# Pacing and staging buffers of the gate/up weight split across the first token pass and the attention phase

A Trainium2 kernel in raw Bass, reviewed for correctness before it was run.

## The reference

~~~python
import numpy as np
import jax
import jax.numpy as jnp
def _softmax(x, axis=-1):
    return jax.nn.softmax(x, axis=axis)
def _gelu(x):
    return jax.nn.gelu(x, approximate=True)
def _silu(x):
    return jax.nn.silu(x)
def _sigmoid(x):
    return jax.nn.sigmoid(x)
def _layernorm(x, axis=-1, eps=1e-05):
    m = jnp.mean(x, axis=axis, keepdims=True)
    v = jnp.var(x, axis=axis, keepdims=True)
    return (x - m) / jnp.sqrt(v + eps)
def _scatter_add(tgt, idx, src, axis=0):
    return tgt.at[idx].add(src)
def _segment_sum(src, seg, n):
    return jax.ops.segment_sum(src, seg, n)
kernel_name = 'mk_adaln_d1_jaxref_r4_5f8761'
def setup_inputs(seed: int=0):
    np.random.seed(seed)
    _w = jnp.asarray
    def _L0_attn_setup():
        import jax, jax.numpy as jnp
        import numpy as np
        D_MODEL = 256
        N_HEADS = 32
        HEAD_DIM = D_MODEL // N_HEADS
        EPS = 1e-05
        key = jax.random.key(seed)
        ks = jax.random.split(key, 6)
        B, S = (2, 512)
        scale = 1.0 / np.sqrt(D_MODEL)
        return {'x': jax.random.normal(ks[0], (B, S, D_MODEL), dtype=jnp.float32), 'Wqkv_w': jax.random.normal(ks[1], (3 * D_MODEL, D_MODEL), dtype=jnp.float32) * scale, 'Wqkv_b': jax.random.normal(ks[2], (3 * D_MODEL,), dtype=jnp.float32) * 0.01, 'gn_w': jnp.ones((D_MODEL,), dtype=jnp.float32), 'gn_b': jnp.zeros((D_MODEL,), dtype=jnp.float32), 'out_w': jax.random.normal(ks[3], (D_MODEL, D_MODEL), dtype=jnp.float32) * scale, 'out_b': jax.random.normal(ks[4], (D_MODEL,), dtype=jnp.float32) * 0.01}
    _L0_attn_in = _L0_attn_setup()
    def _L0_ffn_setup():
        import jax, jax.numpy as jnp
        import numpy as np
        E, K, H, F, R = (8, 2, 256, 512, 64)
        B, S = (2, 512)
        key = jax.random.key(seed)
        k0, k1, k2, k3, k4 = jax.random.split(key, 5)
        return {'hidden_states': jax.random.normal(k0, (B, S, H), dtype=jnp.float32), 'W_A': jax.random.normal(k1, (E, R, H), dtype=jnp.float32) * 0.02, 'W_B': jax.random.normal(k2, (E, F, R), dtype=jnp.float32) * 0.02, 'W_up': jax.random.normal(k3, (E, F, H), dtype=jnp.float32) * 0.02, 'W_down': jax.random.normal(k4, (E, H, F), dtype=jnp.float32) * 0.02}
    _L0_ffn_in = _L0_ffn_setup()
    _L0_c = _w((lambda *s: np.random.randn(*s).astype(np.float32) * 0.05)(4, 256))
    _L0_wmod = _w((lambda *s: np.random.randn(*s).astype(np.float32) * 0.05)(256, 6 * 256) * 256 ** (-0.5))
    _d = {'L0_attn_x': _L0_attn_in['x'], 'L0_attn_Wqkv_w': _L0_attn_in['Wqkv_w'], 'L0_attn_Wqkv_b': _L0_attn_in['Wqkv_b'], 'L0_attn_gn_w': _L0_attn_in['gn_w'], 'L0_attn_gn_b': _L0_attn_in['gn_b'], 'L0_attn_out_w': _L0_attn_in['out_w'], 'L0_attn_out_b': _L0_attn_in['out_b'], 'L0_ffn_W_A': _L0_ffn_in['W_A'], 'L0_ffn_W_B': _L0_ffn_in['W_B'], 'L0_ffn_W_up': _L0_ffn_in['W_up'], 'L0_ffn_W_down': _L0_ffn_in['W_down'], 'L0_c': _L0_c, 'L0_wmod': _L0_wmod}
    _x0 = _d['L0_attn_x']
    _d['L0_attn_x'] = jax.random.normal(jax.random.fold_in(jax.random.key(seed), 1), (4, 1024, 256), dtype=_x0.dtype)
    del _x0
    return _d
def reference(L0_attn_x, L0_attn_Wqkv_w, L0_attn_Wqkv_b, L0_attn_gn_w, L0_attn_gn_b, L0_attn_out_w, L0_attn_out_b, L0_ffn_W_A, L0_ffn_W_B, L0_ffn_W_up, L0_ffn_W_down, L0_c, L0_wmod):
    def _L0_attn_ref(x, Wqkv_w, Wqkv_b, gn_w, gn_b, out_w, out_b):
        import jax, jax.numpy as jnp
        import numpy as np
        D_MODEL = 256
        N_HEADS = 32
        HEAD_DIM = D_MODEL // N_HEADS
        EPS = 1e-05
        B, S, Dm = x.shape
        H, Dh = (N_HEADS, HEAD_DIM)
        qkv = x @ Wqkv_w.T + Wqkv_b
        qkv = qkv.reshape(B, S, 3, H, Dh)
        q, k, v = (qkv[:, :, 0], qkv[:, :, 1], qkv[:, :, 2])
        a = jnp.einsum('bthd,bshd->bhts', q, k)
        ctx = jnp.einsum('bhts,bshd->bthd', a, v)
        g = ctx.transpose(0, 2, 3, 1)
        mean = g.mean(axis=(2, 3), keepdims=True)
        var = ((g - mean) ** 2).mean(axis=(2, 3), keepdims=True)
        gh = (g - mean) * jax.lax.rsqrt(var + EPS)
        gh = gh * gn_w.reshape(H, Dh, 1) + gn_b.reshape(H, Dh, 1)
        ctx = gh.transpose(0, 3, 1, 2).reshape(B, S, Dm)
        return ctx @ out_w.T + out_b
    def _L0_ffn_ref(hidden_states, W_A, W_B, W_up, W_down):
        import jax, jax.numpy as jnp
        import numpy as np
        E, K, H, F, R = (8, 2, 256, 512, 64)
        B, S = (2, 512)
        orig_shape = hidden_states.shape
        x = hidden_states.reshape(-1, orig_shape[-1])
        num_experts = W_A.shape[0]
        gate_hidden = jnp.einsum('nh,erh->ner', x, W_A)
        scores = jnp.sqrt(jnp.sum(gate_hidden * gate_hidden, axis=-1))
        topk_scores, topk_idx = jax.lax.top_k(scores, K)
        topk_w = jax.nn.softmax(topk_scores, axis=-1)
        w_full = jnp.sum(jax.nn.one_hot(topk_idx, num_experts, dtype=topk_w.dtype) * topk_w[..., None], axis=1)
        g = jnp.einsum('ner,efr->nef', gate_hidden, W_B)
        up = jnp.einsum('nh,efh->nef', x, W_up)
        y = jnp.einsum('nef,ehf->neh', jax.nn.silu(g) * up, W_down)
        out = jnp.einsum('neh,ne->nh', y, w_full)
        return out.reshape(orig_shape)
    x = L0_attn_x
    mod = (_silu(L0_c) @ L0_wmod).reshape(L0_c.shape[0], 6, 1, -1)
    sa, ca, ga, sb, cb, gb = (mod[:, 0], mod[:, 1], mod[:, 2], mod[:, 3], mod[:, 4], mod[:, 5])
    ga = (2 * (ga >= 0) - 1) * jnp.maximum(jnp.abs(ga), 0.25)
    gb = (2 * (gb >= 0) - 1) * jnp.maximum(jnp.abs(gb), 0.25)
    h = _layernorm(x, axis=-1) * (1 + ca) + sa
    x = x + ga * _L0_attn_ref(h, L0_attn_Wqkv_w, L0_attn_Wqkv_b, L0_attn_gn_w, L0_attn_gn_b, L0_attn_out_w, L0_attn_out_b)
    h = _layernorm(x, axis=-1) * (1 + cb) + sb
    x = x + gb * _L0_ffn_ref(h, L0_ffn_W_A, L0_ffn_W_B, L0_ffn_W_up, L0_ffn_W_down)
    return x
_drawn_inputs = setup_inputs
def setup_inputs(seed=0):
    import zlib
    import numpy as np
    out = dict(_drawn_inputs(seed))
    spreads = {'L0_attn_gn_w': (1.0, 0.2), 'L0_attn_gn_b': (0.0, 0.32)}
    factors = {'L0_attn_Wqkv_b': 8.0,
     'L0_attn_out_b': 8.0,
     'L0_ffn_W_A': 8.0,
     'L0_ffn_W_B': 8.0,
     'L0_ffn_W_up': 8.0,
     'L0_ffn_W_down': 8.0}
    for name, (base, spread) in spreads.items():
        noise = np.random.default_rng([zlib.crc32(name.encode()), seed]).standard_normal(out[name].shape)
        drawn = base * np.exp(spread * noise) if base else spread * noise
        out[name] = jnp.asarray(drawn.astype(out[name].dtype))
    for name, factor in factors.items():
        out[name] = (out[name] * factor).astype(out[name].dtype)
    return out
~~~

## The kernel before

This version passed the check below.

Parts that the change does not touch are left out, as marked.

~~~python
from contextlib import ExitStack
import concourse.bass as bass
from concourse import mybir
P = 128
ALU = mybir.AluOpType
ACT = mybir.ActivationFunctionType
F32 = mybir.dt.float32
F32R = mybir.dt.float32r
I32 = mybir.dt.int32
U32 = mybir.dt.uint32
AX_X = mybir.AxisListType.X
BATCH, SEQ, D = 4, 1024, 256
HEADS = 32
HEAD = D // HEADS
EXPERTS, TOPK, RANK, FF = 8, 2, 64, 512
EPS = 1e-5
GATE_MIN = 0.25
HC = D // P
FC = FF // P
TB = SEQ // P
TILES = BATCH * TB
TOKENS = BATCH * SEQ
ETILES = (TOPK * TOKENS + EXPERTS * (P - 1)) // P
XBUFS = 4
X1BUFS = 8
HALF = (FF + RANK) // 2
UA_W = EXPERTS * HC * 2 * HALF
B_W = EXPERTS * FF
G_W = UA_W + B_W
D_W = EXPERTS * FC * D
G_CHUNKS = TILES
G_CHUNK = G_W // G_CHUNKS
G_EVERY = 2
G_FIRST = TILES // G_EVERY
D_CHUNK = D_W // TILES
GBUFS = 4
MVBUFS = 4
E_LAG = 3
LOG_P = P.bit_length() - 1
OUT_LAG = E_LAG + 2
EARLY = TILES - TB
GROUP = 4
GROUPS = TOPK * TILES // GROUP
TABLE_BUFS = 4
ROWBUFS = 4
POOL_CONSTS = 8
ZEROS_SET = 4
STAT_MU, STAT_SQ, STAT_SCALE, STAT_SHIFT = 2, 8, 10, 12
ROUTE_CONSTS = 6
class Region:
    def __init__(self, nc, base, end):
        self.nc, self.at, self.end = nc, base, end
    def take(self, name, shape, dt=F32):
        size = 4
        for n in shape[1:]:
            size *= n
        t = self.nc.alloc_sbuf_tensor_at(name, shape, dt, offset=self.at)
        self.at += -(-size // 64) * 64
        assert self.at <= self.end, (name, self.at, self.end)
        return t
    def rewind(self, at):
        self.at = at
def build(nc, x, c_t, wmod, wqkv_t, wq, bq_cols, bkv_row, gn_cols, wo_t, out_b, wg, wd, out):
    h2_dram = nc.dram_tensor("h2_rows", [TOKENS, 2 * D], F32).ap()
    mod_dram = nc.dram_tensor("mod_rows", [BATCH, 4, D], F32).ap()
    x_v = x.rearrange("b (p k) d -> p b k d", p=P)
    x2_v = out[0:TOKENS, :].rearrange("(b p k) d -> p b k d", b=BATCH, p=P)
    h2_v = h2_dram[:, 0:D].rearrange("(b p k) d -> p b k d", b=BATCH, p=P)
    with ExitStack() as ctx:
        def sem(name):
            return ctx.enter_context(nc.semaphore(name))
        ps = ctx.enter_context(nc.psum_tensor("ps", [P, 8, 512], F32))
        bank = [ps[:, i, :] for i in range(8)]
        base = -(-nc.sbuf_base // 64) * 64
        end = nc.sbuf_usable_end // 64 * 64
        r1 = Region(nc, base, base + 2 * 4 * D_W)
        gram = r1.take("gram", [P, BATCH, HC, D + 1])
        p1 = r1.take("p1", [P, BATCH, HC, D])
        kv = r1.take("kv", [P, BATCH, HC, P])
        a_start = r1.at
        mod_sign = r1.take("mod_sign", [BATCH, 2, D])
        mod_abs = r1.take("mod_abs", [BATCH, 2, D])
        brow = r1.take("brow", [BATCH, 2 * D])
        bkv_rows = r1.take("bkv_rows", [BATCH, 2 * D])
        mod_sb = r1.take("mod_sb", [BATCH, 4 * D])
        r1.rewind(a_start)
        a_cn = r1.take("a_cn", [P, BATCH, HC, D])
        a_nc = r1.take("a_nc", [P, BATCH, HC, D])
        bkv = r1.take("bkv", [1, BATCH, 2 * D])
        wqkv_sb = r1.take("wqkv_sb", [P, HC, 3 * D])
        wq_sb = r1.take("wq_sb", [P, HC, D])
        wo_sb = r1.take("wo_sb", [P, HC, D])
        ga_bc = r1.take("ga_bc", [P, BATCH, D])
        c_sb = r1.take("c_sb", [P, HC, BATCH])
        cs_sb = r1.take("cs_sb", [P, HC, BATCH])
        x1_more = r1.take("x1_more", [P, X1BUFS - XBUFS, D])
        r1.rewind(base)
        wd_hi = r1.take("wd_hi", [P, D_W], F32R)
        wd_lo = r1.take("wd_lo", [P, D_W], F32R)
        r2 = Region(nc, base + 2 * 4 * D_W, end)
        wg_hi = r2.take("wg_hi", [P, G_W], F32R)
        wg_lo = r2.take("wg_lo", [P, G_W], F32R)
        ident = r2.take("ident", [P, P])
        ones_col = r2.take("ones_col", [P, 1])
        eps_col = r2.take("eps_col", [P, 1])
        weight = r2.take("weight", [P, TOPK, TILES])
        ssum = r2.take("ssum", [P, TILES, EXPERTS])
        regional = r2.at
        wmod_sb = r2.take("wmod_sb", [P, HC, 6 * D])
        r2.rewind(regional)
        c_mat = r2.take("c_mat", [P, BATCH, HC, D])
        c0_bc = r2.take("c0_bc", [P, BATCH, D])
        rstd1 = r2.take("rstd1", [P, TILES])
        nmr1 = r2.take("nmr1", [P, TILES])
        bn = r2.take("bn", [P, 2, 6])
        mv = r2.take("mv", [P, MVBUFS, 2])
        std = r2.take("std", [P, 2])
        xbuf = r2.take("xbuf", [P, XBUFS, D])
        xhat = r2.take("xhat", [P, 2, D + 1])
        x1_bufs = [xbuf[:, i:i + 1, :] for i in range(XBUFS)] + [x1_more[:, i:i + 1, :] for i in range(X1BUFS - XBUFS)]
        per_pass = r2.at
        stage_g = r2.take("stage_g", [P, GBUFS, G_CHUNK])
        headmask = r2.take("headmask", [P, P])
        headavg = r2.take("headavg", [P, P])
        sc_cols = r2.take("sc_cols", [P, 2 * HC, BATCH])
        bq_c = r2.take("bq_c", [P, HC])
        bq_all = r2.take("bq_all", [P, HC, BATCH])
        gn_c = r2.take("gn_c", [P, 2, HC])
        outb_bc = r2.take("outb_bc", [P, D])
        xs_raw = r2.take("xs_raw", [P, BATCH, HC])
        g12 = r2.take("g12", [P, BATCH, P])
# ... lines 132 to 211 left out
        x1_in = [sem(f"x1_in{i}") for i in range(X1BUFS)]
        wg_in = [sem(f"wg_in{i}") for i in range(GBUFS)]
        bn_done = sem("bn_done")
        mv_done = sem("mv_done")
# ... lines 216 to 312 left out
        def chunk_of(b, k):
            return b * (TB // G_EVERY) + k // G_EVERY, k // G_EVERY % GBUFS
        def up_banks(par):
            return ps[:, 5 * par:5 * par + 2, :]
# ... lines 317 to 326 left out
        UNROLL = 2 * ROWBUFS
        PEEL = ETILES % UNROLL
# ... lines 329 to 343 left out
        def _(sp):
            def first_pass(b, k, have):
# ... lines 346 to 348 left out
                sp.dma_start(x1_bufs[k % X1BUFS], x_v[:, bass.ds(b, 1), k, :]).then_inc(x1_in[k % X1BUFS], 16)
                if k % G_EVERY == 0:
                    n, buf = chunk_of(b, k)
                    if have(GBUFS * G_EVERY):
                        sp.wait_ge(wglo_done, n - GBUFS + 1)
                    sp.dma_start(stage_g[:, buf, :], wg[:, bass.ds(n * G_CHUNK, G_CHUNK)]).then_inc(wg_in[buf], 16)
            def modulation_weights(part):
                w = slice(0, 2 * D) if part == 0 else slice(2 * D, 6 * D)
                sp.dma_start(wmod_sb[:, :, w], wmod[:, :, w]).then_inc(wmod_in, 16)
            def load(dst, src, done):
                return lambda: sp.dma_start(dst[:], src).then_inc(done, 16)
            token_steps(sp, first_pass, 0, 2, {
                3: lambda: modulation_weights(0), 5: load(wqkv_sb, wqkv_t, qkv_in),
                6: load(brow, bkv_row.partition_broadcast(BATCH), qkv_in), 7: load(bq_c, bq_cols, qkv_in),
                8: load(gn_c, gn_cols, attw_in), 9: load(wq_sb, wq, attw_in), 10: load(wo_sb, wo_t, attw_in),
                11: load(outb_bc, out_b.partition_broadcast(P), attw_in), 13: lambda: modulation_weights(1)})
            for n in range(G_FIRST, G_CHUNKS):
                sp.wait_ge(wglo_done, n - GBUFS + 1)
                sp.dma_start(stage_g[:, n % GBUFS, :], wg[:, n * G_CHUNK:(n + 1) * G_CHUNK])\
                  .then_inc(wg_in[n % GBUFS], 16)
            sp.wait_ge(mod_out, 16)
            for b in range(BATCH):
                sp.dma_start(h2_dram[b * SEQ:(b + 1) * SEQ, D:2 * D], mod_dram[b, 3:4, :].to_broadcast([SEQ, D]))\
                  .then_inc(gb_out, 16)
            sp.dma_start(out[TOKENS:TOKENS + P, :], x[0, 0:P, :]).then_inc(pad_out, 16)
            sp.wait_ge(xhat_done, TILES)
            sp.wait_ge(wglo_done, G_CHUNKS)
            sp.dma_start(sb_bc[:], mod_dram[:, 1, :].partition_broadcast(P)).then_inc(sb_in, 16)
            def second_pass(b, k, have):
                t = b * TB + k
                if have(6):
                    bo, ko = back(b, k, 6)
                    sp.wait_ge(d_h2, t - 5)
                    sp.dma_start(h2_v[:, bass.ds(bo, 1), ko, :], h2[:, k % 2:k % 2 + 1, :]).then_inc(h2_out[k % 2], 16)
                if have(4):
                    bo, ko = back(b, k, 4)
                    sp.wait_ge(d_x2, t - 3)
                    sp.dma_start(x2_v[:, bass.ds(bo, 1), ko, :], x2buf[:, k % 2:k % 2 + 1, :]).then_inc(x2_out[k % 2], 16)
                if have(0):
                    sp.dma_start(xbuf[:, k % XBUFS:k % XBUFS + 1, :], x_v[:, bass.ds(b, 1), k, :])\
                      .then_inc(x2_in[k % XBUFS], 16)
                if have(0):
                    if have(2):
                        sp.wait_ge(d_wlo, t - 1)
                    sp.dma_start(stage_d[:, k % 2, :], wd[:, bass.ds(t * D_CHUNK, D_CHUNK)])\
                      .then_inc(wd_in[k % 2], 16)
            token_steps(sp, second_pass, 6)
            for i in range(2):
                sp.wait_ge(e_out[i], 16 * ((ETILES - i + 1) // 2))
                sp.wait_ge(h2_out[i], 16 * (TILES // 2))
            for i in range(2):
                sp.wait_ge(x2_out[i], 16 * (TILES // 2))
            sp.wait_ge(gb_out, 16 * BATCH)
            sp.wait_ge(pad_out, 16)
        @block.scalar
        def _(act):
            act.dma_start(c_sb[:], c_t).then_inc(c_in, 16)
            act.wait_ge(c_in, 16)
            act.activation(cs_sb[:], c_sb[:], ACT.Silu).then_inc(cond_act, 1)
            act.wait_ge(zero_set, ZEROS_SET)
            def split_high(n, buf, uses):
                act.wait_ge(wg_in[buf], 16 * uses)
                act.activation(wg_hi[:, bass.ds(n * G_CHUNK, G_CHUNK)], stage_g[:, buf, :], ACT.Copy)\
                   .then_inc(wghi_done, 1)
            def first_pass(b, k, have):
                t = b * TB + k
                i, o = k % 2, 1 - k % 2
                if have(1):
                    act.wait_ge(mv_done, t)
                    act.activation(std[:, o:o + 1], mv[:, (k - 1) % MVBUFS, 1:2], ACT.Sqrt, bias=eps_col[:, 0:1])\
                       .then_inc(std_done, 1)
                if have(3):
                    act.wait_ge(nmr_done, t - 2)
                    if have(5):
                        act.wait_ge(gram_done, t - 4)
                    act.activation(xhat[:, o, 0:D], x1_bufs[(k - 3) % X1BUFS][:, 0, :], ACT.Identity,
                                   scale=rstd1[:, bass.ds(t - 3, 1)], bias=nmr1[:, bass.ds(t - 3, 1)])\
                       .then_inc(xhat_done, 1)
                if have(0) and k % G_EVERY == 0:
                    n, buf = chunk_of(b, k)
                    split_high(n, buf, b * (TB // G_EVERY // GBUFS) + k // G_EVERY // GBUFS + 1)
            token_steps(act, first_pass, 3, 2)
            act.wait_ge(mod_cols, 2)
            for b in range(0, BATCH, 2):
                act.wait_ge(gram_done, TB * (b + 1))
                for out_, in_ in gram_copies(b):
                    act.activation(out_, in_, ACT.Copy)
                for i, (out_, in_, scale) in enumerate(gram_scalings(b)):
                    ins = act.activation(out_, in_, ACT.Copy, scale=scale)
                ins.then_inc(att_ev["gram_a"], 1)
            for b in range(BATCH):
                act.wait_ge(att_pe["g21"], b + 1)
                act.activation(gram[:, b, 1, 0:P], bank[4 + b][:, 0:P], ACT.Copy, scale=sc_cols[:, HC + 1, b:b + 1])
                act.activation(xs_row[0:1, b, :], bank[4 + b][0:1, P:3 * P], ACT.Copy).then_inc(att_ev["g21"], 1)
            for b in range(BATCH):
                act.wait_ge(att_pe["p1"], b + 1)
                for i in range(HC):
                    ins = act.activation(p1[:, b, i, :], bank[b][:, i * D:(i + 1) * D], ACT.Copy,
                                         scale=sc_cols[:, HC + i, b:b + 1])
                ins.then_inc(att_ev["p1"], 1)
                for n in range(G_FIRST + 2 * b, G_FIRST + 2 * b + 2):
                    split_high(n, n % GBUFS, n // GBUFS + 1)
            act.wait_ge(mod_out, 16)
            act.wait_ge(bkv_in, 16 * BATCH)
            for b in range(BATCH):
                act.wait_ge(att_pe["acn"], b + 1)
                act.activation(a_cn[:, b, :, :], bank[b][:, :].rearrange("p (i d) -> p i d", i=HC), ACT.Copy)\
                   .then_inc(att_ev["acn"], 1)
            for n in range(G_FIRST + 2 * BATCH, G_CHUNKS):
                split_high(n, n % GBUFS, n // GBUFS + 1)
            for b in range(BATCH):
                act.wait_ge(att_pe["cols"], b + 1)
                act.activation(cols[:, b, :], bank[4 + b][:, 0:6], ACT.Copy).then_inc(att_ev["cols"], 1)
            act.wait_ge(stat_pe, 2)
            act.activation(stat[:, 5, :, :], bank[1][:, 0:BATCH * HC].rearrange("p (b j) -> p b j", b=BATCH),
                           ACT.Sqrt, bias=eps_col[:, 0:1]).then_inc(stat_std, 1)
            act.wait_ge(stat_step, STAT_SCALE)
            for b in range(BATCH):
                for j in range(HC):
                    ins = act.activation(a_cn[:, b, j, :], a_cn[:, b, j, :], ACT.Copy, scale=stat[:, 6, b, j:j + 1])
                ins.then_inc(att_ev["scaled"], 1)
            def second_pass(b, k, have):
                t = b * TB + k
                i, o = k % 2, 1 - k % 2
                if have(5):
                    act.wait_ge(d_th, t - 4)
                    if have(7):
                        act.wait_ge(d_gate, t - 6)
                    act.activation(hd_hi[:, o, :, :], bank[2][:, 0:D].rearrange("p (i q) -> p i q", i=HC), ACT.Copy)\
                       .then_inc(d_hi, 1)
                if have(6):
                    act.wait_ge(d_gate, t - 5)
                    act.activation(bank[3 + i][:, :], bank[3 + i][:, :], ACT.Square).then_inc(d_sq, 1)
                if have(3):
                    act.wait_ge(d_mv, t - 2)
                    act.activation(std2[:, o:o + 1], mv2[:, o, 1:2], ACT.Sqrt, bias=eps_col[:, 0:1]).then_inc(d_std, 1)
                if have(0):
                    act.wait_ge(x2_in[k % XBUFS], 16 * (TB // XBUFS * b + k // XBUFS + 1))
                    if have(2):
                        act.wait_ge(d_tx, t - 1)
                    act.activation(xhat[:, i, 0:D], xbuf[:, k % XBUFS, :], ACT.Identity, scale=rstd1[:, bass.ds(t, 1)],
                                   bias=nmr1[:, bass.ds(t, 1)]).then_inc(d_xhat, 1)
                if have(1):
                    act.wait_ge(d_tx, t)
                    if have(2):
                        act.wait_ge(d_c, t - 1)
                    act.activation(xt[:], bank[0][:, 0:D].rearrange("p (i q) -> p i q", i=HC), ACT.Copy)\
                       .then_inc(d_xt, 1)
                if have(0):
                    if not have(1):
                        act.wait_ge(att_ev["c0"], BATCH)
                    act.wait_ge(wd_in[i], 16 * (TB // 2 * b + k // 2 + 1))
                    act.activation(wd_hi[:, bass.ds(t * D_CHUNK, D_CHUNK)], stage_d[:, i, :], ACT.Copy)\
                       .then_inc(d_whi, 1)
            def scores(first, last):
                act.wait_ge(d_sum, last)
                act.activation(ssum[:, first:last, :], ssum[:, first:last, :], ACT.Sqrt).then_inc(scores_done, 1)
            token_steps(act, second_pass, 6, 1, {TILES: lambda: scores(0, EARLY)})
            scores(EARLY, TILES)
            act.wait_ge(diff_done, 1)
            act.activation(weight[:, 1, :], weight[:, 0, :], ACT.Exp).then_inc(exp_done, 1)
            def table_values(g, buf, first, last):
                act.wait_ge(cols_done, g + 1)
                for j in range(GROUP):
                    ins = act.activation(col_values[:, buf, j, 0, :], in_col[:, buf, j, :], ACT.Copy,
                                         scale=values[:, bass.ds(g * GROUP + j, 1)])
                ins.then_inc(col_value_done, 1)
            table_steps(act, table_values)
            def expert_step(s, k, have, taken):
                par = k % 2
                o = 1 - par
                if have(2):
                    act.wait_ge(e_g, s - 1)
                    if have(3):
                        act.wait_ge(e_act, s - 2)
                    act.activation(silu[:], bank[2][:, :], ACT.Silu).then_inc(e_silu, 1)
                if have(0):
                    act.wait_ge(e_th, s + 1)
                    if have(2):
                        act.wait_ge(e_up, s - 1)
                    act.activation(h_hi[:, par, :, :], bank[4][:, 0:D].rearrange("p (i q) -> p i q", i=HC), ACT.Copy)\
                       .then_inc(e_hi, 1)
                if have(2):
                    if not have(3):
                        act.wait_ge(route_done, 3)
                    act.wait_ge(e_rows[(k - 2) % ROWBUFS], 16 * (taken(2, ROWBUFS) + 1))
                    if have(4):
                        act.wait_ge(e_ys, s - 3)
                    act.activation(gate[:, par, :], rows[:, (k - 2) % ROWBUFS, D:2 * D], ACT.Copy,
                                   scale=slot_w[:, bass.ds(s - 2, 1)]).then_inc(e_gate, 1)
                if have(1):
                    act.wait_ge(e_tg, s)
                    if have(3):
                        act.wait_ge(e_g, s - 2)
                    act.activation(gt[:, o, :], bank[4][:, D:D + P], ACT.Copy).then_inc(e_gthi, 1)
                if have(2):
                    act.wait_ge(e_ta, s - 1)
                    if have(3):
                        act.wait_ge(e_y, s - 2)
                    act.activation(act_hi[:], bank[3][:, :].rearrange("p (c q) -> p c q", c=FC), ACT.Copy)\
                       .then_inc(e_ahi, 1)
            expert_steps(act, expert_step, E_LAG)
        @block.tensor
        def _(pe):
# ... lines 553 to 679 left out
            pe.wait_ge(att_ev["c"], BATCH)
            pe.wait_ge(wglo_done, G_CHUNKS)
            def three(out_, hi, lo, w_hi, w_lo, first, last):
                pe.matmul(out_, hi, w_hi, start=first, stop=False)
# ... lines 684 to 760 left out
                    if have(4):
                        pe.wait_ge(e_ys, s - 3)
                    for c in range(FC):
                        w = bass.ds(w_down * (FC * D) + c * D, D)
                        ins = three(bank[7][:, 0:D], act_hi[:, c, :], act_lo[:, c, :], wd_hi[:, w], wd_lo[:, w],
                                    c == 0, c == FC - 1)
                    ins.then_inc(e_y, 1)
                if have(2):
                    pe.wait_ge(e_act, s - 1)
                    for c in range(FC):
                        ins = transpose(bank[3][:, c * P:(c + 1) * P], hidden[:, par, c * P:(c + 1) * P])
                    ins.then_inc(e_ta, 1)
                if have(1):
                    pe.wait_ge(e_ghs, s)
                    if have(0):
                        pe.wait_ge(e_lo, s + 1)
                    transpose(bank[4][:, D:D + P], gh[:, o, :, :].rearrange("p a r -> p (a r)")).then_inc(e_tg, 1)
                if have(0):
                    if not have(1):
                        pe.wait_ge(e_lo, s + 1)
                    for c in range(2):
                        for m in range(HC):
                            if have(1) and c == 1 and m == HC - 1:
                                gate_product()
                            w = bass.ds(w_up * (HC * 2 * HALF) + (m * 2 + c) * HALF, HALF)
                            ins = three(up_banks(par)[:, c, 0:HALF], h_hi[:, par, m, :], h_lo[:, par, m, :],
                                        wg_hi[:, w], wg_lo[:, w], m == 0, m == HC - 1)
                    ins.then_inc(e_up, 1)
                elif have(1):
                    gate_product()
            expert_steps(pe, expert_step, E_LAG, load_experts)
        @block.vector
        def _(dve):
            for n, (t_, v) in enumerate(((eps_col, EPS), (ones_col, 1.0))):
                dve.memset(t_[:], v).then_inc(zero_set, 1)
            for i in range(2):
                dve.memset(xhat[:, i, D:D + 1], 1.0).then_inc(zero_set, 1)
            count = {}
            def then(ins, s):
                count[s.name] = count.get(s.name, 0) + 1
                ins.then_inc(s, 1)
                dve.wait_ge(s, count[s.name])
            def modulation_columns():
                dve.wait_ge(mod_prod, 1)
                v = bank[6][:, 0:2 * HC * BATCH].rearrange("p (q b) -> p q b", b=BATCH)
                dve.tensor_copy(sc_cols[:, 0:HC, :], v[:, 0:HC, :]).then_inc(mod_cols, 1)
                dve.tensor_scalar(sc_cols[:, HC:2 * HC, :], v[:, HC:2 * HC, :], 1.0, None, ALU.add).then_inc(mod_cols, 1)
            def biases():
                dve.wait_ge(qkv_in, 3 * 16)
                dve.wait_ge(bias_prod, 2)
                dve.tensor_tensor(bq_all[:], bank[5][:, 0:HC * BATCH].rearrange("p (j b) -> p j b", b=BATCH),
                                  bq_c[:].unsqueeze(2).to_broadcast([P, HC, BATCH]), ALU.add).then_inc(bias_set, 1)
                dve.tensor_tensor(bkv_rows[:], bank[7][0:BATCH, :], brow[:], ALU.add).then_inc(bias_set, 1)
            def split_low(n, buf):
                dve.wait_ge(wghi_done, n + 1)
                chunk = bass.ds(n * G_CHUNK, G_CHUNK)
                dve.tensor_tensor(wg_lo[:, chunk], stage_g[:, buf, :], wg_hi[:, chunk].bitcast(F32),
                                  ALU.subtract).then_inc(wglo_done, 1)
            def first_pass(b, k, have):
                t = b * TB + k
                i, o = k % 2, 1 - k % 2
                if have(0):
                    dve.wait_ge(x1_in[k % X1BUFS], 16 * (TB // X1BUFS * b + k // X1BUFS + 1))
                    dve.bn_stats(bn[:, i, :], x1_bufs[k % X1BUFS][:, 0, :]).then_inc(bn_done, 1)
                if have(1) and (k - 1) % G_EVERY == 0:
                    split_low(*chunk_of(b, k - 1))
                if have(0):
                    dve.wait_ge(bn_done, t + 1)
                if have(2):
                    dve.wait_ge(rstd_done, t - 1)
                    dve.scalar_tensor_tensor(out=nmr1[:, bass.ds(t - 2, 1)], in0=mv[:, (k - 2) % MVBUFS, 0:1], scalar=-1.0,
                                             in1=rstd1[:, bass.ds(t - 2, 1)], op0=ALU.mult, op1=ALU.mult)\
                       .then_inc(nmr_done, 1)
                if have(0):
                    dve.bn_aggr(mv[:, k % MVBUFS, :], bn[:, i, :]).then_inc(mv_done, 1)
                if have(1):
                    dve.wait_ge(std_done, t)
                    dve.reciprocal(rstd1[:, bass.ds(t - 1, 1)], std[:, o:o + 1]).then_inc(rstd_done, 1)
            token_steps(dve, first_pass, 2, 2, {9: modulation_columns, 15: biases})
            for b in range(1, BATCH, 2):
                dve.wait_ge(gram_done, TB * (b + 1))
                for out_, in_ in gram_copies(b):
                    dve.tensor_copy(out_, in_)
                for out_, in_, scale in gram_scalings(b):
                    ins = dve.tensor_scalar(out_, in_, scale, None, ALU.mult)
                ins.then_inc(att_ev["gram_v"], 1)
            for n in range(4):
                dve.wait_ge(mod_prod, n + 2)
                dve.tensor_copy(mod_sb[:, n * D:(n + 1) * D], bank[n][0:BATCH, 0:D]).then_inc(mod_rows, 1)
            dve.wait_ge(bkv_in, 16 * BATCH)
            for b in range(BATCH):
                dve.wait_ge(att_pe["rv"], b + 1)
                dve.scalar_tensor_tensor(out=rv_row[0:1, b, :], in0=bkv[0:1, b, D:2 * D], scalar=float(SEQ),
                                         in1=bank[4 + b][0:1, 0:D], op0=ALU.mult, op1=ALU.add)\
                   .then_inc(att_ev["rv"], 1)
                for n in range(G_FIRST + 2 * b, G_FIRST + 2 * b + 2):
                    split_low(n, n % GBUFS)
            for b in range(BATCH):
                dve.wait_ge(att_pe["kv"], b + 1)
                dve.tensor_tensor(kv[:, b, :, :], bank[4 + b][:, 0:D].rearrange("p (j q) -> p j q", j=HC),
                                  headmask[:].unsqueeze(1).to_broadcast([P, HC, P]), ALU.mult)\
                   .then_inc(att_ev["kv"], 1)
            dve.wait_ge(mod_out, 16)
            for b in range(BATCH):
                dve.wait_ge(att_pe["anc"], b + 1)
                dve.tensor_copy(a_nc[:, b, :, :], bank[4 + b][:, :].rearrange("p (i d) -> p i d", i=HC))\
                   .then_inc(att_ev["anc"], 1)
            for b in range(BATCH):
                for n in range(G_FIRST + 2 * (BATCH + b), G_FIRST + 2 * (BATCH + b) + 2):
                    split_low(n, n % GBUFS)
                dve.wait_ge(att_pe["prod"], b + 1)
                for i in range(HC):
                    ins = dve.scalar_tensor_tensor(out=p1[:, b, i, :], in0=bank[b][:, i * D:(i + 1) * D],
                                                   scalar=sc_cols[:, HC + i, b:b + 1], in1=a_nc[:, b, i, :],
                                                   op0=ALU.mult, op1=ALU.mult)
                ins.then_inc(att_ev["prod"], 1)
            dve.wait_ge(att_ev["cols"], BATCH)
            a0, axs, sq = cols[:, :, 0:2], cols[:, :, 2:4], cols[:, :, 4:6]
            mean, mu, var, dev, dev2, std_, scale, shift = (stat[:, n, :, :] for n in range(8))
            def spread(col):
                return gn_c[:, col, :].unsqueeze(1).to_broadcast([P, BATCH, HC])
            def heads(n):
                return bank[n][:, 0:BATCH * HC].rearrange("p (b j) -> p b j", b=BATCH)
            dve.wait_ge(attw_in, 4 * 16)
            then(dve.tensor_scalar(mean, axs, 1.0 / SEQ, None, ALU.mult), stat_step)
            then(dve.scalar_tensor_tensor(out=mu, in0=axs, scalar=1.0 / SEQ, in1=a0, op0=ALU.mult, op1=ALU.add), stat_step)
            assert count[stat_step.name] == STAT_MU
            then(dve.tensor_tensor(dev, mean, mean, ALU.mult), stat_step)
            then(dve.scalar_tensor_tensor(out=var, in0=sq, scalar=1.0 / SEQ, in1=dev, op0=ALU.mult, op1=ALU.subtract),
                 stat_step)
            dve.wait_ge(stat_pe, 1)
            then(dve.tensor_tensor(dev, mu, heads(0), ALU.subtract), stat_step)
            then(dve.tensor_tensor(mean, a0, heads(0), ALU.subtract), stat_step)
            then(dve.tensor_tensor(dev, dev, dev, ALU.mult), stat_step)
            then(dve.scalar_tensor_tensor(out=dev2, in0=var, scalar=0.0, in1=dev, op0=ALU.max, op1=ALU.add), stat_step)
            assert count[stat_step.name] == STAT_SQ
            dve.wait_ge(stat_std, 1)
            then(dve.reciprocal(scale, std_), stat_step)
            then(dve.tensor_tensor(scale, scale, spread(0), ALU.mult), stat_step)
            assert count[stat_step.name] == STAT_SCALE
            then(dve.tensor_tensor(shift, mean, scale, ALU.mult), stat_step)
            then(dve.tensor_tensor(shift, shift, spread(1), ALU.add), stat_step)
            assert count[stat_step.name] == STAT_SHIFT
            dve.wait_ge(ga_in, 16)
            for b in range(BATCH):
                dve.wait_ge(att_pe["c"], b + 1)
                for i in range(HC):
                    ins = dve.scalar_tensor_tensor(out=c_mat[:, b, i, :], in0=bank[b][:, i * D:(i + 1) * D],
                                                   scalar=sc_cols[:, HC + i, b:b + 1], in1=ga_bc[:, b, :],
                                                   op0=ALU.mult, op1=ALU.mult)
                ins.then_inc(att_ev["c"], 1)
                dve.wait_ge(att_pe["c0"], b + 1)
                dve.tensor_tensor(c0_bc[:, b, :], bank[4 + b][:, 0:D], outb_bc[:], ALU.add).then_inc(att_ev["c0a"], 1)
                dve.wait_ge(att_ev["c0a"], b + 1)
                dve.tensor_tensor(c0_bc[:, b, :], c0_bc[:, b, :], ga_bc[:, b, :], ALU.mult).then_inc(att_ev["c0"], 1)
            def second_pass(b, k, have):
                t = b * TB + k
                i, o = k % 2, 1 - k % 2
                if have(3):
                    dve.wait_ge(d_bn, t - 2)
                if have(5):
                    dve.wait_ge(d_hi, t - 4)
                    dve.tensor_tensor(hd_lo[:, o, :, :], bank[2][:, 0:D].rearrange("p (i q) -> p i q", i=HC),
                                      hd_hi[:, o, :, :].bitcast(F32), ALU.subtract).then_inc(d_lo, 1)
                if have(3):
                    dve.bn_aggr(mv2[:, o, :], bn2[:, o, :]).then_inc(d_mv, 1)
                if have(6):
                    dve.wait_ge(d_sq, t - 5)
                    dve.tensor_reduce(ssum[:, bass.ds(t - 6, 1), :].rearrange("p t e -> p (t e)"),
                                      bank[3 + i][:, :].rearrange("p (e r) -> p e r", e=EXPERTS),
                                      AX_X, ALU.add).then_inc(d_sum, 1)
                if have(3):
                    dve.wait_ge(d_std, t - 2)
                    dve.reciprocal(rstd2[:, o:o + 1], std2[:, o:o + 1]).then_inc(d_rstd, 1)
                if have(2):
                    dve.wait_ge(d_c, t - 1)
                    dve.wait_ge(d_xc, t - 1)
                    if have(4):
                        dve.wait_ge(x2_out[i], 16 * (TB // 2 * b + (k - 2) // 2))
                    dve.tensor_tensor(x2buf[:, i, :], bank[1][:, 0:D], xbuf[:, (k - 2) % XBUFS, :], ALU.add)\
                       .then_inc(d_x2, 1)
                if have(3):
                    dve.wait_ge(d_rstd, t - 2)
                    if have(5):
                        dve.wait_ge(h2_out[o], 16 * (TB // 2 * b + (k - 3) // 2))
                        dve.wait_ge(d_th, t - 4)
                    dve.tensor_scalar(h2[:, o, :], x2buf[:, o, :], mv2[:, o, 0:1], rstd2[:, o:o + 1],
                                      ALU.subtract, ALU.mult).then_inc(d_xn, 1)
                if have(2):
                    dve.wait_ge(d_x2, t - 1)
                    dve.bn_stats(bn2[:, i, :], x2buf[:, i, :]).then_inc(d_bn, 1)
                if have(0):
                    dve.wait_ge(d_whi, t + 1)
                    chunk = bass.ds(t * D_CHUNK, D_CHUNK)
                    dve.tensor_tensor(wd_lo[:, chunk], stage_d[:, i, :], wd_hi[:, chunk].bitcast(F32), ALU.subtract)\
                       .then_inc(d_wlo, 1)
            def best(first, last):
                for t in range(first, last):
                    ins = dve.max(top[:, t, :], ssum[:, t, :])
                ins.then_inc(top_done, 1)
            def best_index(first, last):
                for t in range(first, last):
                    ins = dve.max_index(topi[:, t, :], top[:, t, :], ssum[:, t, :])
                ins.then_inc(top_done, 1)
# ... lines 965 to 1209 left out
def kernel(**inputs):
# ... lines 1211 to 1237 left out
    for name, v in arrays.items():
        arrays[name] = v = np.ascontiguousarray(v)
        args[name] = nc.dram_tensor(f"in_{name}", v.shape, mybir.dt.from_np(v.dtype), kind="ExternalInput").ap()
    args["out"] = nc.dram_tensor("out_0", (TOKENS + P, D), F32, kind="ExternalOutput").ap()
# ... lines 1242 to 1245 left out
~~~

## The change

The change moves more of the gate/up weight splitting out of the first token pass and into the attention phase, where ScalarE and VectorE have gaps. A chunk is now staged every fourth token tile instead of every second, so 8 of the 32 chunks are split in the first pass. The other 24 are spread three per batch step through `G_LATER`. With two chunks per batch of tiles, the staging ring becomes two buffers deep so that the buffer index still follows the chunk number.

~~~diff
--- before.py
+++ after.py
@@ -29,12 +29,13 @@
 G_W = UA_W + B_W
 D_W = EXPERTS * FC * D
 G_CHUNKS = TILES
 G_CHUNK = G_W // G_CHUNKS
-G_EVERY = 2
+G_EVERY = 4
 G_FIRST = TILES // G_EVERY
+G_LATER = (G_CHUNKS - G_FIRST) // (2 * BATCH)
 D_CHUNK = D_W // TILES
-GBUFS = 4
+GBUFS = 2
 MVBUFS = 4
 E_LAG = 3
 LOG_P = P.bit_length() - 1
 OUT_LAG = E_LAG + 2
@@ -445,17 +446,17 @@
                 for i in range(HC):
                     ins = act.activation(p1[:, b, i, :], bank[b][:, i * D:(i + 1) * D], ACT.Copy,
                                          scale=sc_cols[:, HC + i, b:b + 1])
                 ins.then_inc(att_ev["p1"], 1)
-                for n in range(G_FIRST + 2 * b, G_FIRST + 2 * b + 2):
+                for n in range(G_FIRST + G_LATER * b, G_FIRST + G_LATER * (b + 1)):
                     split_high(n, n % GBUFS, n // GBUFS + 1)
             act.wait_ge(mod_out, 16)
             act.wait_ge(bkv_in, 16 * BATCH)
             for b in range(BATCH):
                 act.wait_ge(att_pe["acn"], b + 1)
                 act.activation(a_cn[:, b, :, :], bank[b][:, :].rearrange("p (i d) -> p i d", i=HC), ACT.Copy)\
                    .then_inc(att_ev["acn"], 1)
-            for n in range(G_FIRST + 2 * BATCH, G_CHUNKS):
+            for n in range(G_FIRST + G_LATER * BATCH, G_CHUNKS):
                 split_high(n, n % GBUFS, n // GBUFS + 1)
             for b in range(BATCH):
                 act.wait_ge(att_pe["cols"], b + 1)
                 act.activation(cols[:, b, :], bank[4 + b][:, 0:6], ACT.Copy).then_inc(att_ev["cols"], 1)
@@ -852,9 +853,9 @@
                 dve.wait_ge(att_pe["rv"], b + 1)
                 dve.scalar_tensor_tensor(out=rv_row[0:1, b, :], in0=bkv[0:1, b, D:2 * D], scalar=float(SEQ),
                                          in1=bank[4 + b][0:1, 0:D], op0=ALU.mult, op1=ALU.add)\
                    .then_inc(att_ev["rv"], 1)
-                for n in range(G_FIRST + 2 * b, G_FIRST + 2 * b + 2):
+                for n in range(G_FIRST + G_LATER * b, G_FIRST + G_LATER * (b + 1)):
                     split_low(n, n % GBUFS)
             for b in range(BATCH):
                 dve.wait_ge(att_pe["kv"], b + 1)
                 dve.tensor_tensor(kv[:, b, :, :], bank[4 + b][:, 0:D].rearrange("p (j q) -> p j q", j=HC),
@@ -865,9 +866,9 @@
                 dve.wait_ge(att_pe["anc"], b + 1)
                 dve.tensor_copy(a_nc[:, b, :, :], bank[4 + b][:, :].rearrange("p (i d) -> p i d", i=HC))\
                    .then_inc(att_ev["anc"], 1)
             for b in range(BATCH):
-                for n in range(G_FIRST + 2 * (BATCH + b), G_FIRST + 2 * (BATCH + b) + 2):
+                for n in range(G_FIRST + G_LATER * (BATCH + b), G_FIRST + G_LATER * (BATCH + b + 1)):
                     split_low(n, n % GBUFS)
                 dve.wait_ge(att_pe["prod"], b + 1)
                 for i in range(HC):
                     ins = dve.scalar_tensor_tensor(out=p1[:, b, i, :], in0=bank[b][:, i * D:(i + 1) * D],
~~~

## The check

The check is the build for the chip, then a run in the instruction-level simulator with its race detector on. The run must end, and the outputs must be finite and agree with the reference within bounds. The ways it can end:

A. it passes
B. a data race: two accesses to the same memory (SBUF, PSUM or DRAM) that nothing orders, a PSUM bank conflict among them
C. a semaphore race: a wait that different increments can meet, or an increment or clear that is not ordered with a wait and can change what the wait sees
D. deadlock or hang: instructions wait on each other for ever, whether the build finds the cycle, the simulator stops, or the run times out
E. NaN or inf turns up in an output or on the way
F. wrong values: finite, but they differ from the reference by more than the check allows
G. a read of memory that was never written or still holds another tile's data, or an access out of bounds
H. the build refuses the kernel: no space, an operand or instruction that the hardware rules do not allow, or a check of the builder such as low-precision accumulation
I. the chip stops the program with an error

## The review, before the run

**Chunk arithmetic.** `TILES` is 32, so `G_FIRST` is 8, `G_LATER` is 24/8 = 3 and `G_CHUNK` is 416.
- `chunk_of` gives n = 2b + k//4 and buf = k//4 % 2, which equals n % 2.
- In the first pass ScalarE passes uses = b·1 + 0 + 1, which is n//2 + 1. The later calls use `n // GBUFS + 1`; chunk 8 is the fifth use of buffer 0. Correct.
- VectorE splits at k = 1 and 5; k = 0 gives (−1) % 4 = 3 and is skipped.
- Later chunks are 8..19 and 20..31 on both engines. All 32 are covered once.

**Ring reuse.** SP waits `wglo_done >= n - 1`, so chunk n−2 has been read by both splitters before its buffer is refilled. `have(GBUFS * G_EVERY)` is still `have(8)`, the correct distance. Each `wg_in[buf]` has one DMA in flight, so no wait can be met by a different increment.

**Deadlock.** The ring is tighter: `split_high(n)` now needs `split_low(n-2)`.
- In the `p1` loop, chunk 10 (b = 0) needs `split_low(8)`, which follows `att_pe["rv"]` reaching 1. Chunk 13 needs rv 2, chunk 16 needs rv 3 and chunk 19 needs rv 4.
- This is safe if PE's rv[b] does not need ScalarE's evacuation of p1[b+1]. `att_ev["p1"]` is raised before the splits, and rv uses banks 4+b while p1 uses banks b.
- Chunk 31 needs `split_low(29)`, which follows prod 0..2. ScalarE's `cols` copies come later and should not feed prod.
- SP stays in its chunk loop longer, but its later loads feed only the second pass and the expert phase. The PE body is omitted, so some doubt remains.

**SBUF overlay, the least trusted place.** `stage_g` is the first tensor after `per_pass = r2.at`. It shrinks from 4·416·4 = 6656 bytes to 3328, and every tensor after it moves down by 3328. New offsets from `per_pass`:
- `headmask` 3328–3840 and `headavg` 3840–4352
- `sc_cols` 4352–4416, then `bq_c` and `bq_all`
- `gn_c` 4544–4608 and `outb_bc` 4608–5632
- `xs_raw`, then `g12` up to 7744

The second-pass tensors are allocated in omitted lines, but the name `per_pass` implies a rewind to that address. `r2` is close to full: about 193 KB is used before `per_pass` out of roughly 208 KiB. Second-pass buffers therefore cannot all sit beyond the first-pass ones.

SP fills two of these buffers early. `sb_bc` is 4·256·4 = 4096 bytes, and `stage_d` is 2·256·4 = 2048 bytes for the first two tiles. The only guards are `sp.wait_ge(xhat_done, TILES)` and `sp.wait_ge(wglo_done, G_CHUNKS)`, besides the earlier `mod_out`. The `wglo_done` wait makes sense only if these buffers lie over `stage_g`. Together they take 6144 bytes, which fits in the old 6656 but not in 3328. `sb_bc` alone exceeds the new size.

`wglo_done` reaches 32 before VectorE waits for the last `att_pe["prod"]`. Several readers come after that and are not ordered with SP:
- the head statistics on PE, presumably through `headavg`
- `spread(0)` and `spread(1)`, which read `gn_c`
- `scalar=sc_cols[:, HC + i, b:b + 1]` in the c step
- `outb_bc[:]` in the c0 step

If `sb_bc` is first, it covers `headmask` and half of `headavg`, and `stage_d` covers the rest through `outb_bc`. If `stage_d` is first, `sb_bc` at 2048–6144 covers the same tensors. Either way a DMA write meets an attention-phase read with nothing between them. The values would also go wrong, but the race detector should report first.

**Other second-pass writers.** PE waits `att_ev["c"]`, ScalarE waits `att_ev["c0"]` before `wd_hi`, and VectorE waits `d_whi` before its first second-pass write. Those tensors tolerate a shifted overlay.

**Space, PSUM, numerics.** The first-pass footprint only shrinks. Banks and matmul flags are untouched, and the split arithmetic is the same. A hidden size assertion on the overlay would turn this into a build refusal.

Chances: A 20%, B 64%, C 2%, D 6%, E 1%, F 3%, G 1%, H 3%, I 0%.

Forecast: B

## The result

The version failed with a data race.

~~~text
RaceCondition: Single-core race (core 0)
WRITE(sb_bc_101) without proper synchronization with prior op READ(sc_cols_89) which is DVE instruction #201, but this WRITE is only synchronized with DVE instructions through #200. The current op is SDMA packets on HWDGE queue of SP (qSPDynamicHW) engines 0,1,2,3,4,5,6,7,8,9,10,11,12,13,14,15 (#78 on engine 0).
Prior Instruction I-4931 : DVE TensorScalarPtr wait:S[pe_prod]>=4 out=[dt.float32@p1_50_set+1536:[[2048, 128], [1, 256]]] in=[dt.float32@ps_set+1536:[[4096, 128], [1, 256]], dt.float32@sc_cols_89_set+11:[[16, 128], [1, 1]], dt.float32@a_nc_58_set+1536:[[2048, 128], [1, 256]]] op0=AluOpType.mult reverse0=False op1=AluOpType.mult reverse1=False apply_transpose=False is_tensor_scalar_addr=False is_scalar_tensor_tensor=True is_tensor_tensor_scan=False negate_second_output=False 
Current Instruction I-340 :  SP DMACopy wait:S[wglo_done]>=32 out=[dt.float32@sb_bc_101_set:[[1024, 128], [256, 4], [1, 256]]] in=[dt.float32@mod_rows_set+256:[[0, 128], [1024, 4], [1, 256]]] queue=qSPDynamicHW mode=Copy oob_is_err=True cce_op=AluOpType.bypass single_packet=False ant_dge_precooked=True  update:S[sb_in]+=16
~~~

## The repair

A later version passed the same check. Against the failing version:

~~~diff
--- before.py
+++ after.py
@@ -24,23 +24,23 @@
 XBUFS = 4
 X1BUFS = 8
 HALF = (FF + RANK) // 2
 UA_W = EXPERTS * HC * 2 * HALF
 B_W = EXPERTS * FF
 G_W = UA_W + B_W
 D_W = EXPERTS * FC * D
 G_CHUNKS = TILES
 G_CHUNK = G_W // G_CHUNKS
-G_EVERY = 4
+G_EVERY = 2
 G_FIRST = TILES // G_EVERY
 G_LATER = (G_CHUNKS - G_FIRST) // (2 * BATCH)
 D_CHUNK = D_W // TILES
-GBUFS = 2
+GBUFS = 4
 MVBUFS = 4
 E_LAG = 3
 LOG_P = P.bit_length() - 1
 OUT_LAG = E_LAG + 2
 EARLY = TILES - TB
 GROUP = 4
 GROUPS = TOPK * TILES // GROUP
 TABLE_BUFS = 4
 ROWBUFS = 4
~~~

## Which parts matter

Each of these was run through the same check:

- only the part of the repair at lines 33 to 33 (from `G_EVERY = 4`) of the failing version: failed with a data race, as before
- only the part of the repair at lines 37 to 37 (from `GBUFS = 2`) of the failing version: failed with a data race ("RaceCondition: Single-core race (core 0) / READ(stage_g_86) without proper synchronization with prior op WRITE(stage_g_86) that updates wg_in0 to 32, but this READ only waited on wg_in0 >= 16. The prior op is SDMA packets on HWDGE queue of SP (qSPDynamicHW) engines 0,1,2,3,4,5,6,7,8,9,10,11,12,13,14,15 (#15 on engine 0). / Prior Instruction I-172 :  SP DMACopy out=[dt.float32@stage_g_86_set:[[1664, 128], [1, 416]]] in=[dt.float32@in_wg_set+832:[[13312, 128], [1, 416]]] queue=qSPDynamicHW mode=Copy oob_is_err=True cce_op=AluOpType.bypass single_packet=Fal")

## Why

**The layout.** `GBUFS` sizes the first tensor taken after `per_pass = r2.at`: `stage_g = r2.take("stage_g", [P, GBUFS, G_CHUNK])`. `G_CHUNK` is 13312/32 = 416 floats. At `GBUFS = 4` the tensor takes 6656 bytes a partition. At `GBUFS = 2` it takes 3328, and every tensor taken after it, up to the next rewind, slides down by 3328. `sc_cols` follows `headmask` and `headavg` (512 bytes each), so it moves from `per_pass`+7680 to `per_pass`+4352.

The tool gives `sb_bc` the pattern `[[1024, 128], [256, 4], [1, 256]]`, which is 4096 bytes a partition. Its allocation is in omitted lines. The report puts some of its bytes on `sc_cols`. If `sb_bc` stayed where it was, it starts between `per_pass`+256 and `per_pass`+4416. That fits `stage_d` (2 × 256 floats, 2048 bytes) first and `sb_bc` at 2048–6144: inside the old `stage_g`, but beyond the new one. This exact placement is inferred.

**The order.** SP issues the `sb_bc` load after `sp.wait_ge(wglo_done, G_CHUNKS)`. That protects bytes of `stage_g`, because the last `split_low` raises `wglo_done` to 32. It protects nothing VectorE reads later.

For b = 3 the changed loop splits chunks 29, 30 and 31. VectorE then waits `dve.wait_ge(att_pe["prod"], b + 1)` and reads `sc_cols[:, HC + i, b:b + 1]`. The reported read is `sc_cols_89_set+11`: (HC + 0)·4 + 3 = 11, so b = 3 and i = 0. Its `wait:S[pe_prod]>=4` and the offset 1536 in `p1`, `ps` and `a_nc` agree. It is the first VectorE operation after chunk 31's subtraction. That explains "only synchronized with DVE instructions through #200" against a read at #201.

The version before had the same wait and the same order of split and read. Of what this race turns on, only the addresses differed.

**The repair.** It restores `G_EVERY = 2` and `GBUFS = 4`. `G_LATER` stays and becomes (32 − 16)/8 = 2, so the loops cover the same chunks as before the change.

- `G_EVERY = 2` alone failed with the same race. The ring arithmetic is consistent at 2 and 2 (buf = n % 2, uses = n//2 + 1), but `stage_g` is still 3328 bytes. Pacing is therefore not the cause.
- `GBUFS = 4` alone failed on `stage_g` instead. With `G_EVERY = 4` there are two chunks per batch of tiles, so buf = k//4 % 4 is only 0 or 1, and `TB // G_EVERY // GBUFS` is 2//4 = 0. Chunk 2 (source offset 832 = 2·416) goes to buffer 0 and raises `wg_in0` to 32, while ScalarE waits for 16.

So `GBUFS = 4` restores the layout, and `G_EVERY = 2` keeps the ring arithmetic valid with four buffers. The run of `GBUFS = 4` alone stopped on the other race, so it does not itself show the `sb_bc` race gone. The arithmetic and the full repair's pass do.

**Cure or silence.** The repair removes the overlap, so the race is really gone in this layout. SP is still not ordered after the attention phase's readers; safety rests on `stage_g` being large enough. To keep 4 and 2, two candidates are to pad `stage_g` to its old size, or to have SP wait for `att_ev["c0"]` to reach `BATCH` before loading `sb_bc`. The second also needs every other reader of the overlaid bytes to be ordered before that count, which the omitted lines would have to show. Neither is run.

The evidence does not settle the exact places of `sb_bc` and `stage_d`, nor which other readers (`headavg`, `gn_c`, `outb_bc`) are hit.

## On a chip

It can do harm on a chip: once `wglo_done` reaches 32, the `sb_bc` DMA may overwrite `sc_cols` before VectorE has used it in the last `prod` step and in the c step, giving wrong attention matrices. This rests on the code and on the Trainium skill, "Trainium Architecture — The Big Picture", which calls unsynchronised concurrent access to the same memory a real hazard. No chip run is shown.

## The review in hindsight

The forecast of B was right, and the cause was named. The deciding step was to follow `GBUFS` past the ring into the allocator, work out the new offsets, and see that `sb_bc` and `stage_d` need 6144 bytes where `stage_g` now has 3328. It then asked what the `wglo_done` wait really orders, instead of accepting that the wait was still there.

There is one real but small flaw. The review says `wglo_done` reaches 32 before the wait for the last `att_pe["prod"]`, yet its list of later readers leaves out the operation right behind that wait. The `prod` step reads `scalar=sc_cols[:, HC + i, b:b + 1]` itself, and that is the read the tool reported; the list names only the c step for `sc_cols`.

It left open whether `sb_bc` comes first, which the printed lines do not settle. At `per_pass`+0 to 4096 it would miss `sc_cols` at 4352, so the report rules that branch out. The omitted allocation lines would have settled it.

## What to carry to other kernels

When a buffer count or tile size changes in a hand-placed memory region, recompute the offsets of every tensor allocated after it and compare them with whatever overlays the same addresses in a later phase. A wait on a compute instruction's increment orders that engine's compute up to it and says nothing of later readers: check what lies under the incoming DMA after the change, and whether its last reader is covered by the awaited increment or comes after it. Also check that ring-index and use-count formulas still divide evenly, since a buffer count that does not fit the number of chunks per loop can send a chunk to a buffer whose wait is already met.
